# A change to a kernel

A Trainium2 kernel in Tile for eight cores. Each change is traced through the code before it is run; then its result is given, and at the end why.

## The reference

~~~python
import numpy as np
import jax
import jax.numpy as jnp
def _softmax(x, axis=-1):
    return jax.nn.softmax(x, axis=axis)
def _gelu(x):
    return jax.nn.gelu(x, approximate=True)
def _silu(x):
    return jax.nn.silu(x)
def _sigmoid(x):
    return jax.nn.sigmoid(x)
def _layernorm(x, axis=-1, eps=1e-5):
    m = jnp.mean(x, axis=axis, keepdims=True)
    v = jnp.var(x, axis=axis, keepdims=True)
    return (x - m) / jnp.sqrt(v + eps)
def _scatter_add(tgt, idx, src, axis=0):
    return tgt.at[idx].add(src)
def _segment_sum(src, seg, n):
    return jax.ops.segment_sum(src, seg, n)
kernel_name = 'mk_conv_preact_d1_conv_nchw128_9bf02f'
def setup_float32(seed: int = 0):
    np.random.seed(seed)
    _w = jnp.asarray
    def _rec_inputs():
        import jax
        import jax.numpy as jnp
        _gk = jax.random.key(0)
        x = -0.000296 + 1 * jax.random.normal(jax.random.fold_in(_gk, 1), (160, 128, 32, 32), jnp.float32)
        return x
    x = _rec_inputs()
    def _L0_conv_setup():
        import jax, jax.numpy as jnp
        import numpy as np
        N = 5
        IN_CH = 128
        OUT_CH = 128
        K = 3
        STRIDE = 1
        PAD = 1
        RES_DENOS = (3.0, 5.0)
        def _ste_floor(v):
            return v + jax.lax.stop_gradient(jnp.floor(v) - v)
        key = jax.random.key(0)
        kx, ku = jax.random.split(key)
        D = IN_CH * OUT_CH * K * K
        x = jax.random.normal(kx, (160, IN_CH, 32, 32), dtype=jnp.float32)
        U = jax.random.normal(ku, (N, D), dtype=jnp.float32) * jnp.sqrt(2.0 / D).astype(jnp.float32)
        return {'x': x, 'U': U}
    _L0_conv_all = _L0_conv_setup()
    _L0_conv_in = {k: v for k, v in _L0_conv_all.items() if k in ('U', )}
    del _L0_conv_all
    return {
        "x": x,
        "L0_conv_U": _L0_conv_in["U"],
    }
def reference_float32(x, L0_conv_U):
    import jax
    import jax.numpy as jnp
    def _L0_conv_ref(x, U):
        import jax, jax.numpy as jnp
        import numpy as np
        N = 5
        IN_CH = 128
        OUT_CH = 128
        K = 3
        STRIDE = 1
        PAD = 1
        RES_DENOS = (3.0, 5.0)
        def _ste_floor(v):
            return v + jax.lax.stop_gradient(jnp.floor(v) - v)
        beta = jnp.max(U)
        alpha = jnp.min(U)
        s1 = (beta - alpha) / RES_DENOS[0]
        v1 = s1 * _ste_floor(U / s1)
        s2 = s1 / RES_DENOS[1]
        v2 = s2 * _ste_floor((U - v1) / s2)
        w = (v1 + v2).reshape(OUT_CH * N, IN_CH, K, K)
        B, C, H, W = x.shape
        xb = x.reshape(B // N, N * C, H, W)
        act = jax.lax.conv_general_dilated(xb, w, window_strides=(STRIDE, STRIDE), padding=[(PAD, PAD), (PAD, PAD)], dimension_numbers=('NCHW', 'OIHW', 'NCHW'), feature_group_count=N)
        b2, c2, h2, w2 = act.shape
        return act.reshape(b2 * N, c2 // N, h2, w2)
    def _gn(v, G=32, eps=1e-5):
        B_, C_, H_, W_ = v.shape
        g = v.reshape(B_, G, C_ // G, H_, W_)
        m = jnp.mean(g, axis=(2, 3, 4), keepdims=True)
        s = jnp.var(g, axis=(2, 3, 4), keepdims=True)
        return ((g - m) / jnp.sqrt(s + eps)).reshape(v.shape)
    def _ln_c(v, eps=1e-6):
        m = jnp.mean(v, axis=1, keepdims=True)
        s = jnp.var(v, axis=1, keepdims=True)
        return (v - m) / jnp.sqrt(s + eps)
    def _ln_t(v, eps=1e-5):
        m = jnp.mean(v, axis=-1, keepdims=True)
        s = jnp.var(v, axis=-1, keepdims=True)
        return (v - m) / jnp.sqrt(s + eps)
    def _to_tokens(v):
        B_, C_, H_, W_ = v.shape
        return v.reshape(B_, C_, H_ * W_).transpose(0, 2, 1)
    def _from_tokens(t, like):
        B_, C_, H_, W_ = like.shape
        return t.transpose(0, 2, 1).reshape(B_, C_, H_, W_)
    x = x + _L0_conv_ref(_gn(x), L0_conv_U)
    return x
def setup_inputs():
    return {k: jnp.asarray(v).astype(jnp.bfloat16) for k, v in setup_float32(0).items()}
def reference(**inputs):
    out = reference_float32(**{k: v.astype(jnp.float32) for k, v in inputs.items()})
    return jax.tree.map(lambda v: v.astype(jnp.bfloat16), out)
~~~

## The kernel

This version passes the check below.

~~~python
import concourse.bass as bass
import concourse.tile as tile
from concourse import mybir
from concourse.libnrt import get_dma_mask_from_physical, logical_to_physical_core_id, PhysicalAddress
from concourse.masks import make_identity
BF = mybir.dt.bfloat16
F32 = mybir.dt.float32
ET = mybir.EngineType
ALU = mybir.AluOpType
ACTF = mybir.ActivationFunctionType
AX = mybir.AxisListType
N_ARMS = 256
COUNTS = (4, 4, 4, 5, 5)
SLOTS = 4
MAGIC = 1.5 * 2.0**23
N_WARM = 24
def input_shard_spec():
    return {}
POS = [(s, p) for s in range(5) for p in range(COUNTS[s])]
FIRST = [sum(COUNTS[:s]) for s in range(5)]
N_POS = len(POS)
MSGS = [[0], [0], [1]] + [[j, j + 1] for j in range(2, N_POS, 2)]
def image_of(rank, j):
    s, p = POS[j]
    shared = 7 * COUNTS[s]
    q = shared + p if rank == 0 else 7 * p + rank - 1
    if q >= 32:
        return None
    return 5 * q + s
def kernel(tc, ins, outs):
    nc = tc.nc
    x_d = ins["x"].rearrange("b c h w -> c b (h w)")
    u_d = ins["L0_conv_U"].rearrange("n (o k) -> n o k", o=128)
    out_d = outs[0].rearrange("b c h w -> c b (h w)")
    with (
        tc.sbuf_pool(name="keep", bufs=1) as keep,
        tc.sbuf_pool(name="work", bufs=3) as work,
        tc.psum_pool(name="ps_t", bufs=3) as ps_t,
        tc.psum_pool(name="ps_c", bufs=4) as ps_c,
        tc.psum_pool(name="ps_s", bufs=1) as ps_s,
        tc.manual_schedule(engines={ET.PE, ET.Activation, ET.DVE, ET.SP, ET.Pool}),
    ):
        recv = {
            (r, k): keep.tile([128, 2, 1024], BF, name=f"recv_{r}_{k}")
            for r in range(1, 8)
            for k in range(SLOTS)
        }
        xt = []
        for m, g in enumerate(MSGS):
            shape = [128, 512] if m < 2 else [128, len(g) * 1024]
            xt.append(keep.tile(shape, BF, name=f"x_{m}"))
        def half_of(j, h):
            if j == 0:
                return xt[h][:, :]
            m = 2 if j == 1 else 3 + (j - 2) // 2
            k = 0 if j == 1 else (j - 2) % 2
            return xt[m][:, 1024 * k + 512 * h : 1024 * k + 512 * h + 512]
        def whole(j):
            m = 2 if j == 1 else 3 + (j - 2) // 2
            k = 0 if j == 1 else (j - 2) % 2
            return xt[m][:, 1024 * k : 1024 * k + 1024]
        ut = [keep.tile([128, 1152], BF, name=f"u_{s}") for s in range(5)]
        wt = [keep.tile([128, 9, 128], BF, name=f"w_{s}") for s in range(5)]
        xp = [keep.tile([128, 34, 34], BF, name=f"xp_{i}") for i in range(4)]
        with tc.collective(
            replica_groups=[list(range(8))],
            shared_outs=[t[:] for t in recv.values()],
            sems=7 * SLOTS + 2,
        ) as cc:
            arrived = {(r, k): cc.sems[(r - 1) * SLOTS + k] for r, k in recv}
            ack = cc.sems[7 * SLOTS :]
            def load(j):
                for arm in tc.SwitchCoreId([ET.SP], n=N_ARMS):
                    for i in j:
                        b = image_of(arm.logical % 8, i)
                        if b is None:
                            continue
                        if i == 0:
                            for h in range(2):
                                nc.sync.dma_start(out=half_of(0, h), in_=x_d[:, b, 512 * h : 512 * h + 512])
                        else:
                            nc.sync.dma_start(out=whole(i), in_=x_d[:, b, :])
            nc.sync.dma_start(out=ut[0][:], in_=u_d[0])
            nc.scalar.dma_start(out=ut[1][:], in_=u_d[1])
            nc.scalar.dma_start(out=ut[2][:], in_=u_d[2])
            nc.scalar.dma_start(out=ut[4][:], in_=u_d[4])
            nc.sync.dma_start(out=ut[3][:], in_=u_d[3])
            warm = keep.tile([128, 512], BF, name="warm")
            nc.vector.memset(warm[:], 0.0)
            ones2 = keep.tile([2, 128], BF, name="ones2")
            nc.vector.memset(ones2[:], 1.0)
            half = keep.tile([128, 1], F32, name="half")
            nc.vector.memset(half[:], -0.5 + 2.0**-20)
            eps = keep.tile([128, 1], F32, name="eps")
            nc.vector.memset(eps[:], 1e-5)
            gmask = keep.tile([128, 128], F32, name="gmask")
            nc.vector.memset(gmask[:], 0.25)
            ident = keep.tile([128, 128], BF, name="ident")
            make_identity(nc, ident[:])
            g3 = gmask[:].rearrange("p (g k) -> p g k", k=4)
            nc.gpsimd.affine_select(
                out=g3, in_=g3, pattern=[[-4, 32], [0, 4]], compare_op=ALU.is_ge,
                fill=0.0, base=0, channel_multiplier=1,
            )
            nc.gpsimd.affine_select(
                out=g3, in_=g3, pattern=[[4, 32], [0, 4]], compare_op=ALU.is_ge,
                fill=0.0, base=3, channel_multiplier=-1,
            )
            for t in xp:
                nc.gpsimd.memset(t[:], 0.0)
            for j in range(N_POS):
                if any(image_of(r, j) is None for r in range(8)):
                    nc.gpsimd.memset(whole(j), 0.0)
            root = keep.tile([128, 1], F32, name="root")
            nc.scalar.activation(out=root[:], in_=eps[:], func=ACTF.Sqrt)
            load(range(N_POS))
            u3 = [u[:].rearrange("p (i t) -> p i t", t=9) for u in ut]
            stage = {}
            def w_turn(s, c):
                pw = ps_t.tile([128, 3, 128], F32, name="pw")
                for t in range(3):
                    nc.tensor.matmul(pw[:, t, :], lhsT=u3[s][:, :, 3 * c + t], rhs=ident[:], start=True, stop=True)
                stage[s, c] = pw
            def w_scale(s, c):
                tf = work.tile([128, 3, 128], F32, name="tf")
                pw = stage.pop((s, c))
                nc.scalar.activation(out=tf[:], in_=pw[:], func=ACTF.Identity, bias=half[:], scale=inv[:])
                stage[s, c] = tf
            def w_round(s, c):
                tf = stage.pop((s, c))
                nc.vector.tensor_scalar(
                    out=wt[s][:, 3 * c : 3 * c + 3, :], in0=tf[:], scalar1=MAGIC, scalar2=-MAGIC,
                    op0=ALU.add, op1=ALU.add,
                )
            def bn(j, mv, i):
                st = work.tile([128, 2, 6], F32, name="st")
                for h in range(2):
                    nc.vector.bn_stats(out=st[:, h, :], in_=half_of(j, h))
                nc.vector.bn_aggr(out=mv[:, i, :], in_=st[:])
            def second_moment(mv, n):
                sq = work.tile([128, n], F32, name="sq")
                nc.vector.tensor_tensor(out=sq[:], in0=mv[:, :, 0], in1=mv[:, :, 0], op=ALU.mult)
                nc.vector.tensor_tensor(out=mv[:, :, 1], in0=mv[:, :, 1], in1=sq[:], op=ALU.add)
            def spread(mvs, n):
                pg = ps_s.tile([128, n, 2], F32, name="pt")
                for i, mv in enumerate(mvs):
                    nc.tensor.matmul(pg[:], lhsT=gmask[:], rhs=mv[:], start=i == 0, stop=i == len(mvs) - 1)
                return pg
            def norm_of(pg, n):
                gm = work.tile([128, n, 2], F32, name="gm")
                nc.vector.tensor_copy(out=gm[:], in_=pg[:])
                var = work.tile([128, n], F32, name="var")
                nc.vector.tensor_tensor(out=var[:], in0=gm[:, :, 0], in1=gm[:, :, 0], op=ALU.mult)
                nc.vector.tensor_tensor(out=var[:], in0=gm[:, :, 1], in1=var[:], op=ALU.subtract)
                nc.vector.tensor_scalar(out=var[:], in0=var[:], scalar1=0.0, scalar2=None, op0=ALU.max)
                std = work.tile([128, n], F32, name="std")
                nc.scalar.activation(out=std[:], in_=var[:], func=ACTF.Sqrt, bias=eps[:])
                rstd = work.tile([128, n], F32, name="rstd")
                nc.vector.reciprocal(out=rstd[:], in_=std[:])
                nb = work.tile([128, n], F32, name="nb")
                nc.vector.scalar_tensor_tensor(
                    out=nb[:], in0=gm[:, :, 0], scalar=-1.0, in1=rstd[:], op0=ALU.mult, op1=ALU.mult
                )
                return [(rstd[:, i : i + 1], nb[:, i : i + 1]) for i in range(n)]
            def normalise(j, ab):
                pad = xp[j % len(xp)]
                if j == 0:
                    for h in range(2):
                        nc.scalar.activation(
                            out=pad[:, 1 + 16 * h : 17 + 16 * h, 1:33],
                            in_=half_of(0, h).rearrange("p (h w) -> p h w", w=32),
                            func=ACTF.Identity, bias=ab[1], scale=ab[0],
                        )
                else:
                    nc.scalar.activation(
                        out=pad[:, 1:33, 1:33], in_=whole(j).rearrange("p (h w) -> p h w", w=32),
                        func=ACTF.Identity, bias=ab[1], scale=ab[0],
                    )
            for i in range(N_WARM):
                pd = ps_c.tile([128, 512], F32, name="ps")
                nc.tensor.matmul(pd[:], lhsT=warm[:, :128], rhs=warm[:], start=True, stop=True)
            for c in range(3):
                w_turn(0, c)
            mx = keep.tile([128, 1152], BF, name="mx")
            mn = keep.tile([128, 1152], BF, name="mn")
            for s in range(1, 5):
                for dst, op in ((mx, ALU.max), (mn, ALU.min)):
                    a = ut[0] if s == 1 else dst
                    nc.vector.tensor_tensor(out=dst[:], in0=a[:], in1=ut[s][:], op=op)
            for n in (576, 288):
                for dst, op in ((mx, ALU.max), (mn, ALU.min)):
                    nc.vector.tensor_tensor(out=dst[:, :n], in0=dst[:, :n], in1=dst[:, n : 2 * n], op=op)
            mm = keep.tile([128, 2], BF, name="mm")
            nc.vector.tensor_reduce(out=mm[:, 0:1], in_=mx[:, :288], axis=AX.X, op=ALU.max)
            nc.vector.tensor_reduce(out=mm[:, 1:2], in_=mn[:, :288], axis=AX.X, op=ALU.min, negate=True)
            junk = keep.tile([128, 512], BF, name="junk")
            mv0 = []
            for h in range(2):
                mv = keep.tile([128, 1, 2], F32, name=f"mv0_{h}")
                nc.scalar.activation(
                    out=junk[:], in_=half_of(0, h), func=ACTF.Identity, scale=1.0 / 1024, accum_out=mv[:, 0, 0:1]
                )
                nc.scalar.activation(
                    out=junk[:], in_=half_of(0, h), func=ACTF.Square, scale=1.0 / 32, accum_out=mv[:, 0, 1:2]
                )
                mv0.append(mv)
            pg = spread(mv0, 1)
            pt = ps_c.tile([2, 128], F32, name="ps")
            nc.tensor.matmul(pt[:], lhsT=mm[:], rhs=ident[:], start=True, stop=True)
            norm = {0: norm_of(pg, 1)[0]}
            normalise(0, norm[0])
            rm = keep.tile([2, 1], BF, name="rm")
            nc.vector.tensor_reduce(out=rm[:], in_=pt[:], axis=AX.X, op=ALU.max)
            pr = ps_c.tile([128, 1], F32, name="ps")
            nc.tensor.matmul(pr[:], lhsT=ones2[:], rhs=rm[:], start=True, stop=True)
            s2 = keep.tile([128, 1], F32, name="s2")
            nc.vector.tensor_scalar(out=s2[:], in0=pr[:], scalar1=1.0 / 15.0, scalar2=None, op0=ALU.mult)
            inv = keep.tile([128, 1], F32, name="inv")
            nc.vector.reciprocal(out=inv[:], in_=s2[:])
            for c in range(3):
                w_scale(0, c)
                w_round(0, c)
            steps = [[] for _ in range(2 * N_POS)]
            box = {}
            def later(k, f, *a):
                steps[k].append(lambda: f(*a))
            def bn_into(key, js, i):
                if i == 0:
                    box[key] = work.tile([128, len(js), 2], F32, name="mv")
                bn(js[i], box[key], i)
                if i == len(js) - 1:
                    second_moment(box[key], len(js))
            def finish(key, js):
                pg = spread([box[key]], len(js))
                for j, ab in zip(js, norm_of(pg, len(js))):
                    norm[j] = ab
            def norm_late(j):
                normalise(j, norm[j])
            later(0, bn_into, "one", [1], 0)
            later(1, finish, "one", [1])
            later(1, norm_late, 1)
            for n in range((N_POS - 2) // 2):
                a, b = 2 * n + 2, 2 * n + 3
                k = 4 * n if n else 1
                later(k, bn_into, n, [a, b], 0)
                later(k + 1, bn_into, n, [a, b], 1)
                later(k + 2, finish, n, [a, b])
                later(k + 2, norm_late, a)
                later(4 * n + 3 if n else 4, norm_late, b)
            for s in range(1, 5):
                for c in range(3):
                    k = 2 * FIRST[s] - 6 + c
                    later(k, w_turn, s, c)
                    later(k, w_scale, s, c)
                    later(k + 1, w_round, s, c)
            for j in range(N_POS):
                s, _ = POS[j]
                pad = xp[j % len(xp)]
                for h in range(2):
                    for f in steps[2 * j + h]:
                        f()
                    ps = ps_c.tile([128, 512], F32, name="ps")
                    for t in range(9):
                        dy, dx = divmod(t, 3)
                        nc.tensor.matmul(
                            ps[:].rearrange("p (h w) -> p h w", w=32), lhsT=wt[s][:, t, :],
                            rhs=pad[:, 16 * h + dy : 16 * h + dy + 16, dx : dx + 32],
                            start=t == 0, stop=t == 8,
                        )
                    half_x = half_of(j, h)
                    nc.vector.scalar_tensor_tensor(
                        out=half_x, in0=ps[:], scalar=s2[:], in1=half_x, op0=ALU.mult, op1=ALU.add
                    )
            def store(src, bs, m):
                if m < 2:
                    nc.sync.dma_start(out=out_d[:, bs[0], 512 * m : 512 * m + 512], in_=src)
                elif len(bs) == 2 and (bs[1] - bs[0]) > 0 and m > 2:
                    step = bs[1] - bs[0]
                    nc.sync.dma_start(
                        out=out_d[:, bs[0] : bs[1] + 1 : step, :], in_=src.rearrange("p (k n) -> p k n", k=2)
                    )
                else:
                    for i, b in enumerate(bs):
                        nc.sync.dma_start(out=out_d[:, b, :], in_=src[:, 1024 * i : 1024 * i + 1024])
            def images(r, m):
                return [b for b in (image_of(r, j) for j in MSGS[m]) if b is not None]
            def span(r, m):
                if m < 2:
                    return slice(0, 512)
                have = [i for i, j in enumerate(MSGS[m]) if image_of(r, j) is not None]
                return slice(1024 * have[0], 1024 * have[-1] + 1024) if have else None
            for arm in tc.SwitchCoreId([ET.Pool, ET.SP], n=N_ARMS):
                me = arm.logical % 8
                chip = arm.logical - me
                phys = lambda rank: PhysicalAddress.from_phys(
                    logical_to_physical_core_id(chip + rank, arm.node_id_4), node_id=arm.node_id_4
                )
                if me:
                    to = phys(0)
                    mask = get_dma_mask_from_physical(arm.pa.phys, to.phys)
                    for m in range(len(MSGS)):
                        at = span(me, m)
                        if at is None:
                            continue
                        if m >= SLOTS and m % 2 == 0:
                            cc.wait_inc(ack[m // 2 % 2], 1, block_collective=True)
                        k = m % SLOTS
                        cc.remote_dma(
                            recv[me, k][:].rearrange("p k n -> p (k n)")[:, at], xt[m][:, at],
                            remote_sem=arrived[me, k], pid=to.pnc, routing_id=to.rid, dma_engine_mask=mask,
                        )
                else:
                    cc.wait_entry_barrier(synchronizes=[recv[1, 0][:]])
                    for m in range(len(MSGS)):
                        bs = images(0, m)
                        if bs:
                            for i, b in enumerate(bs):
                                store(xt[m][:, :512] if m < 2 else xt[m][:, 1024 * i : 1024 * i + 1024], [b], m)
                        for r in range(1, 8):
                            bs = images(r, m)
                            if not bs:
                                continue
                            k = m % SLOTS
                            frm = phys(r)
                            mask = get_dma_mask_from_physical(frm.phys, arm.pa.phys)
                            cc.wait_inc(arrived[r, k], mask.bit_count(), acquire=[recv[r, k][:]])
                            store(recv[r, k][:].rearrange("p k n -> p (k n)")[:, span(r, m)], bs, m)
                            if m % 2 == 1 and m + SLOTS - 1 < len(MSGS) and images(r, m + SLOTS - 1):
                                back = get_dma_mask_from_physical(arm.pa.phys, frm.phys)
                                cc.remote_sem_update(
                                    ack[m // 2 % 2], pid=frm.pnc, routing_id=frm.rid,
                                    dma_engine_mask=back & -back,
                                    release=[recv[r, k - 1][:], recv[r, k][:]],
                                )
~~~

## The check

Each version is built for the chip and then run in the instruction-level simulator with its race detector on. The run must end, and the outputs must be finite and agree with the reference within bounds. A version can fail by a data race, a semaphore race, a deadlock, NaN or inf, wrong values, a read of memory that it has not written, or a refusal by the build. The simulator fills memory that was never written with NaN and refuses most reads of bytes that still belong to an earlier tile. Tile gives a tile its slot at its first write; tiles of one tag take their slots in the order in which the code first writes them, while other ready work may be reordered; a deadlock over slots is found when the kernel is built.

## Change 1, to the kernel above

~~~diff
--- before.py
+++ after.py
@@ -45,6 +45,7 @@
             for r in range(1, 8)
             for k in range(SLOTS)
         }
+        every = keep.tile([2, 8, 1], F32, name="every")
         xt = []
         for m, g in enumerate(MSGS):
             shape = [128, 512] if m < 2 else [128, len(g) * 1024]
@@ -64,15 +65,23 @@
         xp = [keep.tile([128, 34, 34], BF, name=f"xp_{i}") for i in range(4)]
         with tc.collective(
             replica_groups=[list(range(8))],
-            shared_outs=[t[:] for t in recv.values()],
-            sems=7 * SLOTS + 2,
+            shared_outs=[t[:] for t in recv.values()] + [every[:]],
+            sems=7 * SLOTS + 3,
         ) as cc:
             arrived = {(r, k): cc.sems[(r - 1) * SLOTS + k] for r, k in recv}
-            ack = cc.sems[7 * SLOTS :]
-            def load(j):
+            ack = cc.sems[7 * SLOTS : 7 * SLOTS + 2]
+            every_sem = cc.sems[7 * SLOTS + 2]
+            u_flat = ins["L0_conv_U"].rearrange("n k -> (n k)")
+            share = 5 * 128 * 1152 // 8
+            piece = keep.tile([128, share // 128], BF, name="piece")
+            def load(js, ranged=False):
                 for arm in tc.SwitchCoreId([ET.SP], n=N_ARMS):
-                    for i in j:
-                        b = image_of(arm.logical % 8, i)
+                    r = arm.logical % 8
+                    if ranged:
+                        mine = u_flat[r * share : (r + 1) * share].rearrange("(p f) -> p f", p=128)
+                        nc.sync.dma_start(out=piece[:], in_=mine)
+                    for i in js:
+                        b = image_of(r, i)
                         if b is None:
                             continue
                         if i == 0:
@@ -80,11 +89,8 @@
                                 nc.sync.dma_start(out=half_of(0, h), in_=x_d[:, b, 512 * h : 512 * h + 512])
                         else:
                             nc.sync.dma_start(out=whole(i), in_=x_d[:, b, :])
-            nc.sync.dma_start(out=ut[0][:], in_=u_d[0])
-            nc.scalar.dma_start(out=ut[1][:], in_=u_d[1])
-            nc.scalar.dma_start(out=ut[2][:], in_=u_d[2])
-            nc.scalar.dma_start(out=ut[4][:], in_=u_d[4])
-            nc.sync.dma_start(out=ut[3][:], in_=u_d[3])
+            def load_u(s):
+                nc.sync.dma_start(out=ut[s][:], in_=u_d[s])
             warm = keep.tile([128, 512], BF, name="warm")
             nc.vector.memset(warm[:], 0.0)
             ones2 = keep.tile([2, 128], BF, name="ones2")
@@ -95,6 +101,9 @@
             nc.vector.memset(eps[:], 1e-5)
             gmask = keep.tile([128, 128], F32, name="gmask")
             nc.vector.memset(gmask[:], 0.25)
+            for t in xp:
+                nc.vector.memset(t[:, 0:34:33, :], 0.0)
+                nc.vector.memset(t[:, :, 0:34:33], 0.0)
             ident = keep.tile([128, 128], BF, name="ident")
             make_identity(nc, ident[:])
             g3 = gmask[:].rearrange("p (g k) -> p g k", k=4)
@@ -106,14 +115,23 @@
                 out=g3, in_=g3, pattern=[[4, 32], [0, 4]], compare_op=ALU.is_ge,
                 fill=0.0, base=3, channel_multiplier=-1,
             )
-            for t in xp:
-                nc.gpsimd.memset(t[:], 0.0)
-            for j in range(N_POS):
-                if any(image_of(r, j) is None for r in range(8)):
-                    nc.gpsimd.memset(whole(j), 0.0)
             root = keep.tile([128, 1], F32, name="root")
             nc.scalar.activation(out=root[:], in_=eps[:], func=ACTF.Sqrt)
-            load(range(N_POS))
+            load([0], ranged=True)
+            load_u(0)
+            load([1])
+            load_u(1)
+            load([2])
+            load([3])
+            load([4])
+            load([5])
+            load_u(2)
+            for j in range(6, 8):
+                load([j])
+            load_u(3)
+            load_u(4)
+            for j in range(8, N_POS):
+                load([j])
             u3 = [u[:].rearrange("p (i t) -> p i t", t=9) for u in ut]
             stage = {}
             def w_turn(s, c):
@@ -121,10 +139,15 @@
                 for t in range(3):
                     nc.tensor.matmul(pw[:, t, :], lhsT=u3[s][:, :, 3 * c + t], rhs=ident[:], start=True, stop=True)
                 stage[s, c] = pw
-            def w_scale(s, c):
+            def w_scale(s, c, on_dve=False):
                 tf = work.tile([128, 3, 128], F32, name="tf")
                 pw = stage.pop((s, c))
-                nc.scalar.activation(out=tf[:], in_=pw[:], func=ACTF.Identity, bias=half[:], scale=inv[:])
+                if on_dve:
+                    nc.vector.tensor_scalar(
+                        out=tf[:], in0=pw[:], scalar1=inv[:], scalar2=half[:], op0=ALU.mult, op1=ALU.add
+                    )
+                else:
+                    nc.scalar.activation(out=tf[:], in_=pw[:], func=ACTF.Identity, bias=half[:], scale=inv[:])
                 stage[s, c] = tf
             def w_round(s, c):
                 tf = stage.pop((s, c))
@@ -176,54 +199,57 @@
                         out=pad[:, 1:33, 1:33], in_=whole(j).rearrange("p (h w) -> p h w", w=32),
                         func=ACTF.Identity, bias=ab[1], scale=ab[0],
                     )
-            for i in range(N_WARM):
-                pd = ps_c.tile([128, 512], F32, name="ps")
-                nc.tensor.matmul(pd[:], lhsT=warm[:, :128], rhs=warm[:], start=True, stop=True)
+            def warm_up(n):
+                for _ in range(n):
+                    pd = ps_c.tile([128, 512], F32, name="ps")
+                    nc.tensor.matmul(pd[:], lhsT=warm[:, :128], rhs=warm[:], start=True, stop=True)
+            warm_up(7)
+            mm = keep.tile([128, 2], BF, name="mm")
+            for i, op in enumerate((ALU.max, ALU.min)):
+                fold = keep.tile([128, 360], BF, name=f"fold_{i}")
+                nc.vector.tensor_tensor(out=fold[:], in0=piece[:, :360], in1=piece[:, 360:], op=op)
+                nc.vector.tensor_tensor(out=fold[:, :180], in0=fold[:, :180], in1=fold[:, 180:], op=op)
+                nc.vector.tensor_reduce(out=mm[:, i : i + 1], in_=fold[:, :180], axis=AX.X, op=op, negate=i == 1)
+            pt = ps_c.tile([2, 128], F32, name="ps")
+            nc.tensor.matmul(pt[:], lhsT=mm[:], rhs=ident[:], start=True, stop=True)
+            rm = keep.tile([2, 1], F32, name="rm")
+            nc.vector.tensor_reduce(out=rm[:], in_=pt[:], axis=AX.X, op=ALU.max)
+            cc.remote_dma_broadcast_einops(every[:], rm[:], remote_sem=every_sem, repeat="R p f -> S p R f")
+            cc.wait_inc(every_sem, 16, acquire=[every[:]])
+            for j in range(N_POS):
+                if any(image_of(r, j) is None for r in range(8)):
+                    nc.gpsimd.memset(whole(j), 0.0)
+            mv0 = keep.tile([128, 1, 2], F32, name="mv0")
+            bn(0, mv0, 0)
+            second_moment(mv0, 1)
+            warm_up(6)
             for c in range(3):
                 w_turn(0, c)
-            mx = keep.tile([128, 1152], BF, name="mx")
-            mn = keep.tile([128, 1152], BF, name="mn")
-            for s in range(1, 5):
-                for dst, op in ((mx, ALU.max), (mn, ALU.min)):
-                    a = ut[0] if s == 1 else dst
-                    nc.vector.tensor_tensor(out=dst[:], in0=a[:], in1=ut[s][:], op=op)
-            for n in (576, 288):
-                for dst, op in ((mx, ALU.max), (mn, ALU.min)):
-                    nc.vector.tensor_tensor(out=dst[:, :n], in0=dst[:, :n], in1=dst[:, n : 2 * n], op=op)
-            mm = keep.tile([128, 2], BF, name="mm")
-            nc.vector.tensor_reduce(out=mm[:, 0:1], in_=mx[:, :288], axis=AX.X, op=ALU.max)
-            nc.vector.tensor_reduce(out=mm[:, 1:2], in_=mn[:, :288], axis=AX.X, op=ALU.min, negate=True)
-            junk = keep.tile([128, 512], BF, name="junk")
-            mv0 = []
-            for h in range(2):
-                mv = keep.tile([128, 1, 2], F32, name=f"mv0_{h}")
-                nc.scalar.activation(
-                    out=junk[:], in_=half_of(0, h), func=ACTF.Identity, scale=1.0 / 1024, accum_out=mv[:, 0, 0:1]
-                )
-                nc.scalar.activation(
-                    out=junk[:], in_=half_of(0, h), func=ACTF.Square, scale=1.0 / 32, accum_out=mv[:, 0, 1:2]
-                )
-                mv0.append(mv)
-            pg = spread(mv0, 1)
-            pt = ps_c.tile([2, 128], F32, name="ps")
-            nc.tensor.matmul(pt[:], lhsT=mm[:], rhs=ident[:], start=True, stop=True)
+            pg = spread([mv0], 1)
             norm = {0: norm_of(pg, 1)[0]}
             normalise(0, norm[0])
-            rm = keep.tile([2, 1], BF, name="rm")
-            nc.vector.tensor_reduce(out=rm[:], in_=pt[:], axis=AX.X, op=ALU.max)
+            warm_up(6)
+            top = keep.tile([2, 1], BF, name="top")
+            nc.vector.tensor_reduce(out=top[:], in_=every[:].rearrange("p r f -> p (r f)"), axis=AX.X, op=ALU.max)
             pr = ps_c.tile([128, 1], F32, name="ps")
-            nc.tensor.matmul(pr[:], lhsT=ones2[:], rhs=rm[:], start=True, stop=True)
+            nc.tensor.matmul(pr[:], lhsT=ones2[:], rhs=top[:], start=True, stop=True)
             s2 = keep.tile([128, 1], F32, name="s2")
             nc.vector.tensor_scalar(out=s2[:], in0=pr[:], scalar1=1.0 / 15.0, scalar2=None, op0=ALU.mult)
             inv = keep.tile([128, 1], F32, name="inv")
             nc.vector.reciprocal(out=inv[:], in_=s2[:])
-            for c in range(3):
-                w_scale(0, c)
-                w_round(0, c)
+            w_scale(0, 0, on_dve=True)
+            w_scale(0, 1)
+            w_round(0, 0)
+            w_scale(0, 2)
+            w_round(0, 1)
+            w_round(0, 2)
             steps = [[] for _ in range(2 * N_POS)]
+            mids = [[] for _ in range(2 * N_POS)]
             box = {}
             def later(k, f, *a):
                 steps[k].append(lambda: f(*a))
+            def later_mid(k, f, *a):
+                mids[k].append(lambda: f(*a))
             def bn_into(key, js, i):
                 if i == 0:
                     box[key] = work.tile([128, len(js), 2], F32, name="mv")
@@ -244,8 +270,8 @@
                 k = 4 * n if n else 1
                 later(k, bn_into, n, [a, b], 0)
                 later(k + 1, bn_into, n, [a, b], 1)
-                later(k + 2, finish, n, [a, b])
-                later(k + 2, norm_late, a)
+                (later_mid if n else later)(k + 2, finish, n, [a, b])
+                (later_mid if n else later)(k + 2, norm_late, a)
                 later(4 * n + 3 if n else 4, norm_late, b)
             for s in range(1, 5):
                 for c in range(3):
@@ -261,6 +287,9 @@
                         f()
                     ps = ps_c.tile([128, 512], F32, name="ps")
                     for t in range(9):
+                        if t == 5:
+                            for f in mids[2 * j + h]:
+                                f()
                         dy, dx = divmod(t, 3)
                         nc.tensor.matmul(
                             ps[:].rearrange("p (h w) -> p h w", w=32), lhsT=wt[s][:, t, :],
~~~

### Trace

1. The diff, hunk by hunk.
 - `every` is added: [2, 8, 1] F32, in `keep`.
 - `every` joins `shared_outs`; `sems` goes to 7*4+3 = 31; `ack` becomes semaphores 28 and 29, `every_sem` is 30. `piece` [128, 720] BF is new. `load` takes `ranged`.
 - The five direct `ut` loads become `load_u(s)` on SP.
 - The `xp` border memsets move to DVE; the full Pool memset of `xp` is dropped.
 - The Pool memset of `whole(j)` leaves its place before the loads. Loads are split per position and interleaved with `load_u`.
 - `w_scale` gains a DVE form.
 - The min/max work is replaced by a fold of `piece`, a broadcast into `every`, and a wait. The `whole(j)` memset reappears after that wait. `mv0` comes from `bn`.
 - `mids` runs `finish` and `norm_late` at t == 5 of a half.

2. Range pieces. `share = 5*128*1152//8` = 92160, and 92160/128 = 720 columns. Rank 0 reads 0..92159 and rank 7 reads 645120..737279, the end of the 737280 values. The folds go 720 to 360 to 180, then the reduce covers 180 columns. Column 0 of `mm` is a max; column 1 is a negated min. The matmul with `ident` turns it into [2, 128], and `rm` [2, 1] holds the max and minus the min. Every byte of `piece` is loaded by SP before the fold in code order, so Tile orders the read.

3. Exchange. Does 16 match the increments? `remote_dma_broadcast_einops(every[:], rm[:], ..., repeat="R p f -> S p R f")` gives each receiver the eight ranks' [2, 1] values, filling [2, 8, 1]. With 16 engines shared among eight receivers, two increments per sender and eight senders give 16, which is consistent; the printed lines do not show how the engines are divided. `every_sem` is index 30, separate from `arrived` (0..27) and `ack` (28, 29), so no other printed increment can meet the wait. `acquire=[every[:]]` covers the later read into `top`. The values began as bf16, so storing them in BF `top` loses nothing.

4. Padding. `t[:, 0:34:33, :]` covers rows 0 and 33; `t[:, :, 0:34:33]` covers columns 0 and 33. `normalise` writes 1:33 by 1:33, for j = 0 as rows 1..16 and 17..32. All 34 by 34 elements are written before a conv reads them.

5. DVE scaling. `tensor_scalar(out=tf, in0=pw, scalar1=inv, scalar2=half, mult, add)` has one PSUM tensor input and two F32 pointer scalars in SBUF. The Trainium skill page on VectorE requires two [P, 1] scalars to share a dtype, and they do. The order is that of the ScalarE form, scale then bias.

6. First statistics. `bn(0, mv0, 0)` reads `xt[0]` and `xt[1]`, aggregates mean and variance, and `second_moment` turns variance into E[x²]. The old pair of summed halves gave the same two quantities, so one matmul with `gmask` suffices.

7. `mids`. Does `norm_late(a)` overwrite a pad still in use? For n = 1, a = 4 and k+2 = 6, which is j = 3, h = 0, after its fifth matmul. The pad is `xp[0]`, last read by j = 0, while j = 3 reads `xp[3]`. For the last, n = 9: a = 20, step 38, j = 19; `xp[0]` was last read by j = 16. `norm_late(21)` at 39 comes after `finish` at 38. The `spread` matmul goes to the `ps_s` bank, while the open group sits in a `ps_c` bank; the skill page on PSUM ties a `first_mm` clear to the output's own bank, so the group's sum survives. No fault here.

8. Slots. The three `pw` tiles fill `ps_t`; the first three `w_scale` calls follow `inv`, and none of `pg`, `pr` needs a `ps_t` slot. Warm-up tiles and `pt`, `pr` share the four slots of `ps`, and each is consumed by code that does not depend on a later tile. No slot cycle appears.

9. The moved memset. Which positions does `any(image_of(r, j) is None for r in range(8))` select? For s = 0, 1, 2 the count is 4: rank 0 has q = 28..31, and the others have at most 7*3+6 = 27, so none is None. For s = 3, 4 the count is 5: shared = 35, so rank 0 has q = 35..39, all None. FIRST[3] = 4+4+4 = 12. The selected positions are therefore j = 12..21, all ten, and the memset is not inside a SwitchCoreId arm, so every rank executes it.

10. Order of that memset against the load. Previously `nc.gpsimd.memset(whole(j), 0.0)` came before `load(range(N_POS))`, so a real image overwrote the zeros. Now `for j in range(8, N_POS): load([j])` is written first, and the memset comes after `cc.wait_inc(every_sem, 16, ...)`. Both write `whole(j)`, and Tile keeps write-after-write dependencies in code order. The memset waits for the DMA, then zeroes it. Is there any later reload? The changed code has none: `load` is called only in the block before `u3`.

11. Consequence at j = 12 on rank 1: s = 3, p = 0, q = 0, b = 3. The image is loaded into `xt[8][:, 0:1024]`, then zeroed. `bn` sees zeros, so mean 0, variance 0, `std` = sqrt(1e-5), `nb` = 0: everything finite. `normalise` writes zeros, the conv gives 0, and `half_x` = 0*s2 + 0 = 0. Rank 1 sends zeros, and rank 0 stores them as image 3. The last affected image is at j = 21, s = 4, p = 4, for ranks 1..4 (q = 28..31). All 32 images of s = 3 and all 32 of s = 4 come from ranks 1..7, so 64 of 160 output images are zero where the reference has x plus a convolution.

12. Weighing. The dependency makes the overwrite ordered, so it is not a race, and it produces no NaN. It happens on every schedule. The undisclosed engine split in the broadcast is only a residual uncertainty for a hang or semaphore fault. The forecast is a run that ends with finite but wrong values in 64 images.

Verdict before the run: it gives wrong values (chance of passing: 3 in 100).

### Result

The version gave wrong values.

~~~text
AssertionError: relative error 6.325527e-01 > 2e-2
assert 0.6325526559237937 < 0.02
~~~

## Trying a fix

Steps 9 to 11 found this fault: the error 0.63255 against the bound 0.02 is close to sqrt(64/160) = 0.63246, the share of zeroed images. The memset must precede those loads; moving the loads keeps the broadcast ahead of it on Pool.

~~~diff
--- before.py
+++ after.py
@@ -131,6 +131,4 @@
             load_u(3)
             load_u(4)
-            for j in range(8, N_POS):
-                load([j])
             u3 = [u[:].rearrange("p (i t) -> p i t", t=9) for u in ut]
             stage = {}
@@ -220,4 +218,6 @@
                 if any(image_of(r, j) is None for r in range(8)):
                     nc.gpsimd.memset(whole(j), 0.0)
+            for j in range(8, N_POS):
+                load([j])
             mv0 = keep.tile([128, 1, 2], F32, name="mv0")
             bn(0, mv0, 0)
~~~

Each image of positions 12 to 21 is now written after its zeros, and positions without an image stay zero. All loads still precede their first `bn`. The loads wait for the memsets, which follow a broadcast that needs only `piece` and its folds, so no cycle appears. The remaining risk is a fault in the broadcast that the wrong values hid; the arithmetic of the error leaves little room for another wrong value. Chance of passing: 90 in 100.

The patched version passed the check.

The pass confirms that the later memset was the fault; the patched version was not run on a chip. The patch cures it but gives up the early issue of the loads from 12 up. The memset could instead stand before those loads.

"the share of zeroed images" is wrong: the share is 0.4, and 0.63246 is its root. "needs only `piece` and its folds" omits `ident`. "The loads wait for the memsets" holds only for positions 12 to 21.

## Why change 1 failed

The rule is that the later of two ordered writes to the same bytes stands. It comes from the code order together with Tile's write-after-write tracking.

Before the change, the memset loop stood ahead of `load(range(N_POS))`, so an image replaced the zeros on each core that has one. A chip would be harmed too, since the same ordered program stores zeros; this is not run.

The trace in hindsight. Steps 9 and 10 decided it: ten selected positions, then the swapped order of load and memset. Step 11's count recounts correctly, and it fits the printed error if that error is a norm ratio.

Step 8 is false where it says of the warm-up tiles, `pt` and `pr` that "each is consumed by code that does not depend on a later tile": `pd` is written by the warm-up matmul and has no reader. No slot cycle follows.

Step 3 rested on a guess about the engine split. The settled count is 2 per sender to every receiver, 16 in all, so its value was right. Step 12's doubt about a hang or semaphore fault is closed: the failing run ended with a value error, and the patched version keeps that exchange and passes.

To carry over. When loads are interleaved with other work and a placeholder memset moves, check for each buffer that the memset still precedes the load that fills it; a dependency tracker orders the two writes but cannot tell which should win.
